# Attention: the last query block's copy, normalisation and store moved into the start of the next head group

A Trainium2 kernel in raw Bass, reviewed for correctness before it was run.

## The reference

~~~python
import numpy as np
import jax
import jax.numpy as jnp
def _softmax(x, axis=-1):
    return jax.nn.softmax(x, axis=axis)
def _gelu(x):
    return jax.nn.gelu(x, approximate=True)
def _silu(x):
    return jax.nn.silu(x)
def _sigmoid(x):
    return jax.nn.sigmoid(x)
def _layernorm(x, axis=-1, eps=1e-05):
    m = jnp.mean(x, axis=axis, keepdims=True)
    v = jnp.var(x, axis=axis, keepdims=True)
    return (x - m) / jnp.sqrt(v + eps)
def _scatter_add(tgt, idx, src, axis=0):
    return tgt.at[idx].add(src)
def _segment_sum(src, seg, n):
    return jax.ops.segment_sum(src, seg, n)
kernel_name = 'mk_xattn_ffn_d1_seqx_r2_95a615'
def setup_inputs(seed: int=0):
    np.random.seed(seed)
    _w = jnp.asarray
    def _rec_inputs():
        import jax
        import jax.numpy as jnp
        _rk = jax.random.key(seed)
        x = 4.136e-05 + 0.9999 * jax.random.normal(jax.random.fold_in(_rk, 1), (1, 4096, 512), jnp.float32)
        _lenS = 4096 - jax.random.randint(jax.random.fold_in(_rk, 7), (1,), 0, max(1, 4096 // 4) + 1, jnp.int32)
        _lenS2 = 3202 - jax.random.randint(jax.random.fold_in(_rk, 8), (1,), 0, max(1, 3202 // 4) + 1, jnp.int32)
        _ctx_1024P = jax.random.normal(jax.random.fold_in(_rk, 11), (1, 16, 512), jnp.float32)
        _ctx_1024c = jax.random.dirichlet(jax.random.fold_in(_rk, 511), 0.3 * jnp.ones((16,), jnp.float32), (1, 3202))
        _ctx_1024t = jnp.einsum('bsk,bkd->bsd', _ctx_1024c, _ctx_1024P)
        _ctx_1024t = _ctx_1024t * jax.lax.rsqrt(jnp.mean(jnp.square(_ctx_1024t)) + 1e-12) * 0.953939
        ctx_1024 = 7.22013e-05 + 1.00017 * (_ctx_1024t + 0.3 * jax.random.normal(jax.random.fold_in(_rk, 611), (1, 3202, 512), jnp.float32))
        return (x, ctx_1024)
    x, ctx_1024 = _rec_inputs()
    def _L0_xattn_setup():
        import jax, jax.numpy as jnp
        import numpy as np
        B, L_Q, L_KV, D, H = (4, 1024, 1024, 512, 16)
        key = jax.random.key(seed)
        ks = jax.random.split(key, 11)
        s = 0.02
        return {'kv': jax.random.normal(ks[0], (B, L_KV, D), dtype=jnp.float32), 'q': jax.random.normal(ks[1], (B, L_Q, D), dtype=jnp.float32), 'Wq': jax.random.normal(ks[2], (D, D), dtype=jnp.float32) * s, 'bq': jnp.zeros((D,), dtype=jnp.float32), 'Wk': jax.random.normal(ks[3], (D, D), dtype=jnp.float32) * s, 'bk': jnp.zeros((D,), dtype=jnp.float32), 'Wv': jax.random.normal(ks[4], (D, D), dtype=jnp.float32) * s, 'bv': jnp.zeros((D,), dtype=jnp.float32), 'Wo': jax.random.normal(ks[5], (D, D), dtype=jnp.float32) * s, 'bo': jnp.zeros((D,), dtype=jnp.float32)}
    _L0_xattn_all = _L0_xattn_setup()
    _L0_xattn_in = {k: v for k, v in _L0_xattn_all.items() if k in ('Wq', 'bq', 'Wk', 'bk', 'Wv', 'bv', 'Wo', 'bo')}
    del _L0_xattn_all
    def _L0_ffn_setup():
        import jax, jax.numpy as jnp
        import numpy as np
        B, S, D, H, M, E, K = (8, 1024, 512, 1024, 64, 8, 2)
        EH = H // 2
        def _layernorm(x, g, b, eps=1e-05):
            mu = jnp.mean(x, axis=-1, keepdims=True)
            var = jnp.var(x, axis=-1, keepdims=True)
            return (x - mu) * jax.lax.rsqrt(var + eps) * g + b
        key = jax.random.key(seed)
        ks = jax.random.split(key, 16)
        sc = lambda *shape: 1.0 / np.sqrt(shape[0])
        return {'inputs_embeds': jax.random.normal(ks[0], (B, S, D), jnp.float32), 'W_enc': jax.random.normal(ks[1], (D, H), jnp.float32) * sc(D), 'b_enc': jnp.zeros((H,), jnp.float32), 'W_s2c': jax.random.normal(ks[2], (H, M), jnp.float32) * sc(H), 'b_s2c': jnp.zeros((M,), jnp.float32), 'Wr': jax.random.normal(ks[3], (M, E), jnp.float32) * sc(M), 'br': jnp.zeros((E,), jnp.float32), 'W1': jax.random.normal(ks[4], (E, M, EH), jnp.float32) * sc(M), 'b1': jnp.zeros((E, EH), jnp.float32), 'W2': jax.random.normal(ks[5], (E, EH, M), jnp.float32) * sc(EH), 'b2': jnp.zeros((E, M), jnp.float32), 'W_c2s': jax.random.normal(ks[6], (M, H), jnp.float32) * sc(M), 'b_c2s': jnp.zeros((H,), jnp.float32), 'W_dec': jax.random.normal(ks[7], (H, D), jnp.float32) * sc(H), 'b_dec': jnp.zeros((D,), jnp.float32), 'ln_g': jnp.ones((D,), jnp.float32), 'ln_b': jnp.zeros((D,), jnp.float32)}
    _L0_ffn_all = _L0_ffn_setup()
    _L0_ffn_in = {k: v for k, v in _L0_ffn_all.items() if k in ('W_enc', 'b_enc', 'W_s2c', 'b_s2c', 'Wr', 'br', 'W1', 'b1', 'W2', 'b2', 'W_c2s', 'b_c2s', 'W_dec', 'b_dec', 'ln_g', 'ln_b')}
    del _L0_ffn_all
    return {'x': x, 'ctx_1024': ctx_1024, 'L0_xattn_Wq': _L0_xattn_in['Wq'], 'L0_xattn_bq': _L0_xattn_in['bq'], 'L0_xattn_Wk': _L0_xattn_in['Wk'], 'L0_xattn_bk': _L0_xattn_in['bk'], 'L0_xattn_Wv': _L0_xattn_in['Wv'], 'L0_xattn_bv': _L0_xattn_in['bv'], 'L0_xattn_Wo': _L0_xattn_in['Wo'], 'L0_xattn_bo': _L0_xattn_in['bo'], 'L0_ffn_W_enc': _L0_ffn_in['W_enc'], 'L0_ffn_b_enc': _L0_ffn_in['b_enc'], 'L0_ffn_W_s2c': _L0_ffn_in['W_s2c'], 'L0_ffn_b_s2c': _L0_ffn_in['b_s2c'], 'L0_ffn_Wr': _L0_ffn_in['Wr'], 'L0_ffn_br': _L0_ffn_in['br'], 'L0_ffn_W1': _L0_ffn_in['W1'], 'L0_ffn_b1': _L0_ffn_in['b1'], 'L0_ffn_W2': _L0_ffn_in['W2'], 'L0_ffn_b2': _L0_ffn_in['b2'], 'L0_ffn_W_c2s': _L0_ffn_in['W_c2s'], 'L0_ffn_b_c2s': _L0_ffn_in['b_c2s'], 'L0_ffn_W_dec': _L0_ffn_in['W_dec'], 'L0_ffn_b_dec': _L0_ffn_in['b_dec'], 'L0_ffn_ln_g': _L0_ffn_in['ln_g'], 'L0_ffn_ln_b': _L0_ffn_in['ln_b']}
def reference(x, ctx_1024, L0_xattn_Wq, L0_xattn_bq, L0_xattn_Wk, L0_xattn_bk, L0_xattn_Wv, L0_xattn_bv, L0_xattn_Wo, L0_xattn_bo, L0_ffn_W_enc, L0_ffn_b_enc, L0_ffn_W_s2c, L0_ffn_b_s2c, L0_ffn_Wr, L0_ffn_br, L0_ffn_W1, L0_ffn_b1, L0_ffn_W2, L0_ffn_b2, L0_ffn_W_c2s, L0_ffn_b_c2s, L0_ffn_W_dec, L0_ffn_b_dec, L0_ffn_ln_g, L0_ffn_ln_b):
    import jax
    import jax.numpy as jnp
    def _L0_xattn_ref(kv, q, Wq, bq, Wk, bk, Wv, bv, Wo, bo):
        import jax, jax.numpy as jnp
        import numpy as np
        B, L_Q, L_KV, D, H = (4, 1024, 1024, 512, 16)
        Bb, Lkv, Dm = kv.shape
        Lq = q.shape[1]
        hd = Dm // H
        scale = hd ** (-0.5)
        qh = (q @ Wq.T + bq).reshape(Bb, Lq, H, hd).transpose(0, 2, 1, 3)
        kh = (kv @ Wk.T + bk).reshape(Bb, Lkv, H, hd).transpose(0, 2, 1, 3)
        vh = (kv @ Wv.T + bv).reshape(Bb, Lkv, H, hd).transpose(0, 2, 1, 3)
        scores = jnp.einsum('bhqd,bhkd->bhqk', qh, kh) * scale
        mask = jnp.arange(Lkv)[None, :] <= jnp.arange(Lq)[:, None]
        scores = jnp.where(mask[None, None], scores, -jnp.inf)
        attn = jax.nn.softmax(scores, axis=-1)
        out = jnp.einsum('bhqk,bhkd->bhqd', attn, vh)
        out = out.transpose(0, 2, 1, 3).reshape(Bb, Lq, Dm)
        return out @ Wo.T + bo
    def _L0_ffn_ref(inputs_embeds, W_enc, b_enc, W_s2c, b_s2c, Wr, br, W1, b1, W2, b2, W_c2s, b_c2s, W_dec, b_dec, ln_g, ln_b):
        import jax, jax.numpy as jnp
        import numpy as np
        B, S, D, H, M, E, K = (8, 1024, 512, 1024, 64, 8, 2)
        EH = H // 2
        def _layernorm(x, g, b, eps=1e-05):
            mu = jnp.mean(x, axis=-1, keepdims=True)
            var = jnp.var(x, axis=-1, keepdims=True)
            return (x - mu) * jax.lax.rsqrt(var + eps) * g + b
        b, s, d = inputs_embeds.shape
        spikes_enc = jax.nn.sigmoid(inputs_embeds @ W_enc + b_enc)
        flat = spikes_enc.reshape(b * s, -1)
        cont = flat @ W_s2c + b_s2c
        probs = jax.nn.softmax(cont @ Wr + br, axis=-1)
        topk_w, topk_idx = jax.lax.top_k(probs, K)
        topk_w = topk_w / jnp.sum(topk_w, axis=-1, keepdims=True)
        gate = jnp.sum(jax.nn.one_hot(topk_idx, E, dtype=cont.dtype) * topk_w[..., None], axis=1)
        h = jax.nn.relu(jnp.einsum('tm,emh->eth', cont, W1) + b1[:, None, :])
        y = jnp.einsum('eth,ehm->etm', h, W2) + b2[:, None, :]
        expert_out = jnp.einsum('etm,te->tm', y, gate)
        spikes_moe = jax.nn.sigmoid(expert_out @ W_c2s + b_c2s)
        spikes_moe = spikes_moe.reshape(b, s, -1)
        decoded = spikes_moe @ W_dec + b_dec
        return _layernorm(decoded, ln_g, ln_b)
    x = x + _L0_xattn_ref(ctx_1024, _layernorm(x, axis=-1), L0_xattn_Wq, L0_xattn_bq, L0_xattn_Wk, L0_xattn_bk, L0_xattn_Wv, L0_xattn_bv, L0_xattn_Wo, L0_xattn_bo)
    x = x + _L0_ffn_ref(_layernorm(x, axis=-1), L0_ffn_W_enc, L0_ffn_b_enc, L0_ffn_W_s2c, L0_ffn_b_s2c, L0_ffn_Wr, L0_ffn_br, L0_ffn_W1, L0_ffn_b1, L0_ffn_W2, L0_ffn_b2, L0_ffn_W_c2s, L0_ffn_b_c2s, L0_ffn_W_dec, L0_ffn_b_dec, L0_ffn_ln_g, L0_ffn_ln_b)
    return x
_drawn_inputs = setup_inputs
def setup_inputs(seed=0):
    import zlib
    import numpy as np
    out = dict(_drawn_inputs(seed))
    spreads = {'L0_xattn_bq': (0.0, 0.8),
     'L0_xattn_bk': (0.0, 0.8),
     'L0_xattn_bv': (0.0, 0.1),
     'L0_xattn_bo': (0.0, 0.1),
     'L0_ffn_b_enc': (0.0, 0.665),
     'L0_ffn_b_s2c': (0.0, 0.1),
     'L0_ffn_br': (0.0, 0.1),
     'L0_ffn_b1': (0.0, 0.488),
     'L0_ffn_b2': (0.0, 0.375),
     'L0_ffn_b_c2s': (0.0, 0.1),
     'L0_ffn_b_dec': (0.0, 0.1),
     'L0_ffn_ln_g': (1.0, 0.2),
     'L0_ffn_ln_b': (0.0, 0.1)}
    factors = {'L0_xattn_Wq': 8.0, 'L0_xattn_Wk': 8.0}
    for name, (base, spread) in spreads.items():
        noise = np.random.default_rng([zlib.crc32(name.encode()), seed]).standard_normal(out[name].shape)
        drawn = base * np.exp(spread * noise) if base else spread * noise
        out[name] = jnp.asarray(drawn.astype(out[name].dtype))
    for name, factor in factors.items():
        out[name] = (out[name] * factor).astype(out[name].dtype)
    return out
~~~

## The kernel before

This version passed the check below.

Parts that the change does not touch are left out, as marked.

~~~python
from contextlib import ExitStack
import concourse.bass as bass
from concourse import mybir
F32 = mybir.dt.float32
F32R = mybir.dt.float32r
BF16 = mybir.dt.bfloat16
ALU = mybir.AluOpType
ACT = mybir.ActivationFunctionType
AX_X = mybir.AxisListType.X
P = 128
BLK = 512
NQ = 4096
NK = 3202
NK_PAD = 3584
D = 512
DC = D // P
H = 16
HD = 32
HG = P // HD
NG = H // HG
SCALE = HD ** -0.5
EPS = 1e-5
QB = NQ // BLK
KB = NK_PAD // BLK
KT = -(-NK // P)
K_LAST = NK - (KT - 1) * P
MASKED = -1e30
FH = 1024
FC = FH // P
M = 64
E = 8
EH = 512
EC = EH // P
# ... lines 34 to 42 left out
class Tools:
    def __init__(self, nc, ctx):
        self.nc, self.ctx = nc, ctx
    def sb(self, name, shape, dt=F32):
        return self.ctx.enter_context(self.nc.sbuf_tensor(name, shape, dt))
    def banks(self, n, name):
        return [self.ctx.enter_context(self.nc.psum_tensor(f"{name}{i}", [P, BLK], F32)) for i in range(n)]
    def sem(self, name):
        return self.ctx.enter_context(self.nc.semaphore(name))
def project_keys_values(nc, ctxT, wkT, wvT, bk, bv, kT_hi, kT_lo, v_dram):
    ctx = ExitStack()
    with ctx:
# ... lines 55 to 76 left out
        JOBS = 2 * DC
        PAIRS = (KB - 1) // 2
# ... lines 79 to 86 left out
        with nc.Block() as block:
# ... lines 88 to 99 left out
            def _(pool):
                pool.dma_start(bk_col[:, :], bk).then_inc(bias_loaded, 16)
                pool.dma_start(bv_all[:, :], bv.partition_broadcast(P)).then_inc(bias_loaded, 16)
                def store(b, u, before, more):
                    cols = bass.ds(b * BLK, BLK)
                    pool.wait_ge(bank_free, 4 + JOBS * b + DC)
                    pool.dma_start(kT_hi[:, cols].rearrange("(c p) n -> p c n", p=P), as_f32(k_hi[:, u])).then_inc(k_stored[u], 16)
                    pool.dma_start(kT_lo[:, cols].rearrange("(c p) n -> p c n", p=P), as_f32(k_lo[:, u])).then_inc(k_stored[u], 16)
                    pool.wait_ge(bank_free, 4 + JOBS * b + 2 * DC)
                    pool.dma_start(v_dram[cols, :].rearrange("(t p) n -> p t n", p=P), v_out[:, u]).then_inc(v_stored[u], 16)
                blocks(pool, store)
                for u in range(2):
# ... lines 112 to 184 left out
def project_queries(nc, x, wqT, bq, ident, neg_half, eps, qT_hi, qT_lo):
    ctx = ExitStack()
    with ctx:
# ... lines 188 to 212 left out
        PAIRS = QB // 2 - 1
# ... lines 214 to 223 left out
        with nc.Block() as block:
            @block.sync
            def _(sp):
                sp.dma_start(w_in[:, :, :], wqT.rearrange("(c p) n -> p c n", p=P)).then_inc(w_loaded, 16)
                def process(b, u, before, prepare_next):
                    if prepare_next:
                        hold(sp, xn_ready, 4 * b, passed)
                        sp.dma_start(x_in[:, 1 - u], x[bass.ds((b + 1) * BLK, BLK), :].rearrange(
                            "(t p) n -> p t n", p=P)).then_inc(x_loaded[1 - u], 16)
                def first(b, u, before):
                    sp.dma_start(x_in[:, 0], x[0:BLK, :].rearrange("(t p) n -> p t n", p=P)).then_inc(x_loaded[0], 16)
                blocks(sp, first, process)
            @block.gpsimd
            def _(pool):
# ... lines 238 to 243 left out
                def process(b, u, before, prepare_next):
# ... lines 245 to 247 left out
                    pool.wait_ge(q_lo_ready, 4 + DC * (b + 1))
                    pool.dma_start(qT_hi[:, cols].rearrange("(c p) n -> p c n", p=P), as_f32(q_hi[:, u])).then_inc(q_stored[u], 16)
                    pool.dma_start(qT_lo[:, cols].rearrange("(c p) n -> p c n", p=P), as_f32(q_lo[:, u])).then_inc(q_stored[u], 16)
                blocks(pool, prepare, process)
                for u in range(2):
# ... lines 253 to 272 left out
            def _(dve):
                def normalise_stats(b, u):
# ... lines 275 to 277 left out
                    for k in range(4):
                        dve.bn_aggr(mean_var[:, u, k], stats[:, u, k]).then_inc(mv_ready, 1)
                def normalise(b, u):
                    dve.wait_ge(rstd_ready, b + 1)
                    for k in range(4):
# ... lines 283 to 288 left out
                def q_low(b, u, n):
                    dve.wait_ge(q_hi_ready, DC * b + n + 1)
                    dve.scalar_tensor_tensor(q_lo[:, u, n], bank[n][:, :], bq_col[:, n:n + 1], as_f32(q_hi[:, u, n]),
                                             ALU.add, ALU.subtract).then_inc(q_lo_ready, 1)
                def first(b, u, before):
                    dve.sem_inc(q_lo_ready, 4)
                    dve.wait_ge(x_loaded[0], 16)
                    normalise_stats(0, 0)
                    normalise(0, 0)
                    low_parts(0, 0)
                    dve.wait_ge(w_hi_ready, 1)
                    dve.tensor_tensor(wq_lo[:, :, :], w_in[:, :, :], as_f32(wq_hi[:, :, :]), ALU.subtract).then_inc(w_lo_ready, 1)
                    dve.wait_ge(bias_loaded, 16)
                def process(b, u, before, prepare_next):
# ... lines 303 to 306 left out
                    if prepare_next:
                        normalise(b + 1, 1 - u)
                    q_low(b, u, 1)
                    q_low(b, u, 2)
                    if prepare_next:
                        low_parts(b + 1, 1 - u)
                    q_low(b, u, 3)
                blocks(dve, first, process)
            @block.tensor
            def _(pe):
# ... lines 317 to 323 left out
                def process(b, u, before, prepare_next):
                    for n in range(DC):
# ... lines 326 to 331 left out
                        for c in range(DC):
                            cols = slice(n * P, (n + 1) * P)
                            for k, (w, xx) in enumerate(((wq_hi, xT_hi), (wq_hi, xT_lo), (wq_lo, xT_hi))):
                                mm = pe.matmul(bank[n][:, :], w[:, c, cols], xx[:, u, c],
                                               start=(c == 0 and k == 0), stop=(c == DC - 1 and k == 2))
                        mm.then_inc(job_done, 1)
                blocks(pe, prepare, process)
R_HI, R_MID, R_LO, R_MAX = 0, HD, 2 * HD, 3 * HD
R_END = R_MAX + 2 * HG
SLOTS = 5
QBUFS = 4
S_RING, M_RING = 3, 3
PARTS = 8
# ... lines 345 to 348 left out
STEPS = [(j, kt) for j in range(QB) for kt in range(key_tiles(j))]
ST = len(STEPS)
FIRST_STEP = [STEPS.index((j, 0)) for j in range(QB)] + [ST]
def pool_sums(j, kt):
    if j == 0 or kt >= key_tiles(j) - 2:
        return False
    return kt % 3 != 2 if j < QB - 1 else kt % 2 == 1 or kt == 0
def pool_adds(j, kt):
    return pool_sums(j, kt) and kt != 0
PO = sum(pool_adds(j, kt) for j, kt in STEPS)
PO_BEFORE = [sum(pool_adds(j, kt) for j, kt in STEPS[:s]) for s in range(ST + 1)]
def max_units(j):
    units = []
    for r in range(4):
        seen = min((4 * j + r + 1) * P, NK)
        for h in range(HG):
            for c in range(key_chunks(j)):
                n = min(BLK, seen - c * BLK)
                first_masked = (4 * j + r) * P - c * BLK
                masked = min(P, n - first_masked) if first_masked < n else 0
                units.append((r, h, c, n, first_masked, masked))
    return units
UNITS = [max_units(j) for j in range(QB)]
NU = sum(map(len, UNITS))
UNITS_BEFORE = [sum(map(len, UNITS[:j])) for j in range(QB + 1)]
LEAD_BLOCKS = 3
def max_jobs():
    jobs = []
    for j in range(QB):
        for i in range(len(UNITS[j])):
            if j > 0 and i == (0 if j == LEAD_BLOCKS else 3):
                jobs.append((j - 1, None))
            jobs.append((j, i))
    return jobs + [(QB - 1, None)]
MAX_JOBS = max_jobs()
FIRST_LEAD = MAX_JOBS.index((0, None)) + 1
LEAD = MAX_JOBS.index((LEAD_BLOCKS - 1, None))
W_SCORES, W_VALUES = 1, 0.8
PIECES = (0, 1, 2, "values", 3, "denominators")
def plan(first, last):
    t, at = 0, []
    for j, kt in STEPS:
        width = (BLK - max(0, kt - 4 * j) * P) / BLK
        at.append([])
        for piece in PIECES:
            at[-1].append(t)
            if isinstance(piece, int):
                t += W_SCORES * width
            elif piece == "values" or not pool_sums(j, kt):
                t += W_VALUES * width
    jobs = []
    for q in range(FIRST_LEAD if first else LEAD, len(MAX_JOBS)):
        j = MAX_JOBS[q][0]
        release = at[min(FIRST_STEP[j - QBUFS + 1] + 3, ST - 1)][0] if j >= QBUFS - 1 and MAX_JOBS[q][1] is not None else 0
        jobs.append((0, q, release, at[max(0, FIRST_STEP[j] - 3)][0]))
    if not last:
        for q in range(LEAD):
            j = MAX_JOBS[q][0]
# ... lines 407 to 413 left out
    for s in range(ST):
        steps.append([])
        for piece in range(len(PIECES)):
            steps[-1].append([])
            while n < len(jobs) and (when[n] <= at[s][piece] or (s == ST - 1 and piece == len(PIECES) - 1)):
                steps[-1][-1].append(jobs[n][:2])
                n += 1
    return steps
PLANS = {(first, last): plan(first, last) for first, last in ((True, False), (False, False), (False, True))}
def attend(nc, qT_hi, qT_lo, kT_hi, kT_lo, v_dram, aT, ident_b, mask, maskT, head_rows, load_weights):
    ctx = ExitStack()
    with ctx:
# ... lines 426 to 435 left out
        o_sb, den_sb = t.sb("o_sb", [P, 2, BLK]), t.sb("den_sb", [P, 2, BLK])
        rden, a_out = t.sb("rden", [P, BLK]), t.sb("a_out", [P, 2, BLK])
        s_bank, m_bank = t.banks(S_RING, "s_bank"), t.banks(M_RING, "m_bank")
        [o_bank] = t.banks(1, "o_bank")
# ... lines 440 to 451 left out
        pool_added = t.sem("pool_added")
        block_done, block_copied = t.sem("block_done"), t.sem("block_copied")
        rden_ready, a_ready = t.sem("rden_ready"), t.sem("a_ready")
        a_stored = [t.sem("a_stored0"), t.sem("a_stored1")]
        TILES = HG * ST
        def groups(eng, body):
# ... lines 458 to 461 left out
        with nc.Block() as block:
            @block.sync
            def _(sp):
                def load_q(g, j):
                    for row, src in ((R_HI, qT_hi), (R_MID, qT_lo), (R_LO, qT_hi)):
                        sp.dma_start(as_f32(q_sb[j % QBUFS][row:row + HD, :, :]),
                                     src[bass.ds(g * P, P), j * BLK:(j + 1) * BLK].rearrange("(h d) n -> d h n", d=HD)
                                     ).then_inc(q_loaded[j % QBUFS], 16)
                def load_k(g, c):
                    n = min(BLK, KT * P - c * BLK)
                    for row, src in ((R_HI, kT_hi), (R_MID, kT_hi), (R_LO, kT_lo)):
                        sp.dma_start(as_f32(k_sb[row:row + HD, :, c * BLK:c * BLK + n]),
                                     src[bass.ds(g * P, P), c * BLK:c * BLK + n].rearrange("(h d) n -> d h n", d=HD)
                                     ).then_inc(k_loaded[c], 16)
                def load_v(g, c):
                    n = min(BLK, KT * P - c * BLK)
                    sp.dma_start(v_sb[:, 4 * c:4 * c + n // P, :],
                                 v_dram[c * BLK:c * BLK + n, bass.ds(g * P, P)].rearrange("(t p) n -> p t n", p=P)
                                 ).then_inc(v_loaded[c], 16)
                def body(g, first, last):
                    if first:
                        for c in range(KB):
                            if c < QBUFS:
                                load_q(0, c)
                            load_k(0, c)
                            load_v(0, c)
                        load_weights(sp)
                    else:
                        hold(sp, s_done, TILES * g, passed)
                        load_q(g, QBUFS - 1)
                    for j in range(QBUFS, QB):
                        hold(sp, s_done, TILES * g + HG * FIRST_STEP[j - QBUFS + 1], passed)
                        load_q(g, j)
                    if not last:
                        for c in range(KB):
                            if c < QBUFS - 1:
                                hold(sp, s_done, TILES * g + HG * FIRST_STEP[c + QBUFS + 1], passed)
                                load_q(g + 1, c)
                            through = FIRST_STEP[QB - 1] + min(4 * c + 4, KT)
                            hold(sp, s_done, TILES * g + HG * through, passed)
                            load_k(g + 1, c)
                            hold(sp, p_used, ST * g + through, passed)
                            load_v(g + 1, c)
                groups(sp, body)
            @block.gpsimd
            def _(pool):
                pool.memset(ones[:, :], 1.0).then_inc(const_ready, 1)
                def body(g, first, last):
                    for s, (j, kt) in enumerate(STEPS):
                        if not pool_adds(j, kt):
                            continue
                        if kt == 1:
                            reach(pool, block_done, (QB - 1) * g + max(0, j - 2))
                        reach(pool, exp_done, TILES * g + HG * (s + 1))
                        reach(pool, pool_added, PO * g + PO_BEFORE[s])
                        q0 = max(0, kt - 4 * j) * P
                        total = part_sum[:, j % 2, :, q0:]
                        pool.tensor_tensor(total, pT[:, (s - 1) % SLOTS, :, q0:] if kt == 1 else total,
                                           pT[:, s % SLOTS, :, q0:], ALU.add).then_inc(pool_added, 1)
                groups(pool, body)
            @block.scalar
            def _(act):
                def body(g, first, last):
                    def copy_block(j):
                        if j == 0:
                            reach(act, p_used, ST * g + key_tiles(0))
                        else:
                            reach(act, block_done, (QB - 1) * g + j)
                        reach(act, a_ready, QB * g + j - 1)
                        act.activation(o_sb[:, j % 2], o_bank[:, :], ACT.Copy).then_inc(block_copied, 1)
                        act.activation(den_sb[:, j % 2], den_bank[:, :], ACT.Copy).then_inc(block_copied, 1)
                    def store_block(j):
                        reach(act, a_ready, QB * g + j + 1)
                        act.dma_start(aT[bass.ds(g * P, P), j * BLK:(j + 1) * BLK], a_out[:, j % 2]).then_inc(a_stored[j % 2], 16)
                    def max_to_rows(ahead, j):
                        reach(act, maxT_done, QB * (g + ahead) + j + 1)
                        rows = slice(R_MAX, R_END)
                        bank = m_bank[MAX_JOBS.index((j, None)) % M_RING]
                        src = bank[rows, :].unsqueeze(1).to_broadcast([R_END - R_MAX, HG, BLK])
                        act.activation(q_sb[j % QBUFS][rows, :, :], src, ACT.Copy).then_inc(max_rows, 1)
                    def transposed_maxima(jobs):
                        for ahead, q in jobs:
                            if MAX_JOBS[q][1] is None:
                                max_to_rows(ahead, MAX_JOBS[q][0])
                    steps = PLANS[first, last]
                    if first:
                        max_to_rows(0, 0)
                    for s, (j, kt) in enumerate(STEPS):
                        q0 = max(0, kt - 4 * j) * P
                        rows = P if kt < KT - 1 else K_LAST
                        reach(act, p_used, ST * g + s + 1 - SLOTS)
                        reach(act, pool_added, PO * g + (PO_BEFORE[s - SLOTS + 1 + (STEPS[s - SLOTS][1] == 0)] if s >= SLOTS else 0))
                        for jobs, h in zip(steps[s], PIECES):
                            transposed_maxima(jobs)
                            if not isinstance(h, int):
                                continue
                            reach(act, s_done, TILES * g + HG * s + h + 1)
                            act.activation(pT[0:rows, s % SLOTS, h, q0:], s_bank[(HG * s + h) % S_RING][0:rows, q0:],
                                           ACT.Exp, scale=SCALE).then_inc(exp_done, 1)
                        if kt == 0 and j > 0:
                            copy_block(j - 1)
                        if kt == 7:
                            store_block(j - 1)
                    copy_block(QB - 1)
                    store_block(QB - 1)
                groups(act, body)
                for i in range(2):
                    act.wait_ge(a_stored[i], 16 * NG * QB // 2)
            @block.vector
            def _(dve):
                for h in range(HG):
                    dve.tensor_copy(k_sb[R_MAX:R_END, h, :], head_rows[R_MAX:R_END, h:h + 1].to_broadcast([R_END - R_MAX, KT * P])
                                    ).then_inc(const_ready, 1)
                def body(g, first, last):
                    def take_max(ahead, q):
                        j, i = MAX_JOBS[q]
                        if i is None:
                            return
                        r, h, c, n, _, _ = UNITS[j][i]
                        reach(dve, unit_done, NU * (g + ahead) + UNITS_BEFORE[j] + i + 1)
                        dve.tensor_reduce(row_max[:, j % 2, r, h, c:c + 1], m_bank[q % M_RING][:, 0:n], AX_X, ALU.max
                                          ).then_inc(unit_max, 1)
                        if i == len(UNITS[j]) - 1:
                            negate(ahead, j)
                    def negate(ahead, j):
                        before = QB * (g + ahead) + j
                        reach(dve, unit_max, NU * (g + ahead) + UNITS_BEFORE[j + 1])
                        dve.tensor_reduce(neg_max[:, :, :], row_max[:, j % 2, :, :, 0:key_chunks(j)], AX_X, ALU.max,
                                          negate=True).then_inc(neg_ready, 1)
                        reach(dve, neg_ready, 3 * before + 1)
                        reach(dve, maxT_done, before)
                        dve.tensor_copy(neg_parts[:, :, :, 0], neg_max[:, :, :]).then_inc(neg_ready, 1)
                        reach(dve, neg_ready, 3 * before + 2)
                        dve.tensor_tensor(neg_parts[:, :, :, 1], neg_max[:, :, :], neg_parts[:, :, :, 0], ALU.subtract
                                          ).then_inc(neg_ready, 1)
                    def invert(j, part):
                        if part == 0:
                            reach(dve, block_copied, 2 * (QB * g + j + 1))
                        cols = slice(part * BLK // PARTS, (part + 1) * BLK // PARTS)
                        dve.reciprocal(rden[:, cols], den_sb[:, j % 2, cols]).then_inc(rden_ready, 1)
                    def normalise(j):
                        reach(dve, rden_ready, PARTS * (QB * g + j + 1))
                        reach(dve, a_stored[j % 2], 16 * (QB // 2 * g + j // 2))
                        dve.tensor_tensor(a_out[:, j % 2], o_sb[:, j % 2], rden[:, :], ALU.mult).then_inc(a_ready, 1)
                    if first:
                        for q in range(FIRST_LEAD):
                            take_max(0, q)
                    steps = PLANS[first, last]
                    for s, (j, kt) in enumerate(STEPS):
                        for n, jobs in enumerate(steps[s]):
                            for ahead, q in jobs:
                                take_max(ahead, q)
                            if j > 0 and 0 < kt < 5 and n in (1, 4):
                                invert(j - 1, 2 * (kt - 1) + n // 4)
                        if j > 0 and kt == 5:
                            normalise(j - 1)
                    for part in range(PARTS):
                        invert(QB - 1, part)
                    normalise(QB - 1)
                groups(dve, body)
            @block.tensor
            def _(pe):
                pe.wait_ge(const_ready, 1 + HG)
                def body(g, first, last):
                    def bank_free(ahead, q):
                        if q < M_RING:
                            reach(pe, unit_max, NU * (g + ahead))
                            reach(pe, max_rows, QB * (g + ahead))
                            return
                        j, i = MAX_JOBS[q - M_RING]
                        if i is None:
                            reach(pe, max_rows, QB * (g + ahead) + j + 1)
                        else:
                            reach(pe, unit_max, NU * (g + ahead) + UNITS_BEFORE[j] + i + 1)
                    def job(ahead, q):
                        j, i = MAX_JOBS[q]
                        if i is None:
                            transpose_max(ahead, q, j)
                        else:
                            unit(ahead, q, j, i)
                    def unit(ahead, q, j, i):
                        r, h, c, n, first_masked, masked = UNITS[j][i]
                        if i == 0:
                            reach(pe, q_loaded[j % QBUFS], 48 * (QB // QBUFS * (g + ahead) + j // QBUFS + 1))
                        if c == j and r == 0 and h == 0:
                            reach(pe, k_loaded[c], 48 * (g + ahead + 1))
                        bank_free(ahead, q)
                        out = m_bank[q % M_RING]
                        mm = pe.matmul(out[:, 0:n], q_sb[j % QBUFS][0:R_MAX, h, r * P:(r + 1) * P],
                                       k_sb[0:R_MAX, h, c * BLK:c * BLK + n], start=True, stop=not masked)
                        if masked:
                            mm = pe.matmul(out[:, first_masked:n], ident_b[:, :], mask[:, 0:masked], start=False, stop=True)
                        mm.then_inc(unit_done, 1)
                    def transpose_max(ahead, q, j):
                        reach(pe, neg_ready, 3 * (QB * (g + ahead) + j + 1))
                        bank_free(ahead, q)
                        for r in range(4):
                            mm = pe.matmul(m_bank[q % M_RING][R_MAX:R_END, r * P:(r + 1) * P],
                                           neg_parts[:, r].rearrange("p h k -> p (h k)"), ident_b[:, :], start=True, stop=True)
                        mm.then_inc(maxT_done, 1)
                    def scores(s, h):
                        j, kt = STEPS[s]
                        q0 = max(0, kt - 4 * j) * P
                        if h == 0 and kt == 0:
# ... lines 666 to 674 left out
                    def weigh_values(s):
                        j, kt = STEPS[s]
                        q0 = max(0, kt - 4 * j) * P
                        rows = P if kt < KT - 1 else K_LAST
                        if kt < KT - 1:
                            reach(pe, exp_done, TILES * g + HG * (s + 1))
                        else:
                            hold(pe, exp_done, TILES * g + HG * (s + 1), passed_pe)
                        if kt % 4 == 0 and kt // 4 == j:
# ... lines 684 to 686 left out
                        for h in range(HG):
                            mm = pe.matmul(o_bank[h * HD:(h + 1) * HD, q0:], v_sb[0:rows, kt, h * HD:(h + 1) * HD],
                                           pT[0:rows, s % SLOTS, h, q0:], start=kt == 0, stop=kt == key_tiles(j) - 1)
                        if pool_sums(j, kt):
                            mm.then_inc(p_used, 1)
                    def denominators(s):
                        j, kt = STEPS[s]
                        last_tile = kt == key_tiles(j) - 1
                        if not pool_sums(j, kt):
                            q0 = max(0, kt - 4 * j) * P
                            rows = P if kt < KT - 1 else K_LAST
                            if kt == (2 if j else 0):
                                reach(pe, block_copied, 2 * (QB * g + j))
                            for h in range(HG):
                                mm = pe.matmul(den_bank[h * HD:(h + 1) * HD, q0:], ones[0:rows, :], pT[0:rows, s % SLOTS, h, q0:],
                                               start=kt == (2 if j else 0), stop=j == 0 and last_tile)
                            mm.then_inc(p_used, 1)
                        if last_tile and j > 0:
                            reach(pe, pool_added, PO * g + PO_BEFORE[s + 1])
                            for h in range(HG):
                                mm = pe.matmul(den_bank[h * HD:(h + 1) * HD, :], ones[:, :], part_sum[:, j % 2, h], start=False, stop=True)
                            mm.then_inc(block_done, 1)
                    if first:
                        for q in range(FIRST_LEAD):
                            job(0, q)
                    steps = PLANS[first, last]
                    for s in range(ST):
                        for jobs, piece in zip(steps[s], PIECES):
                            for ahead, q in jobs:
                                job(ahead, q)
                            if isinstance(piece, int):
                                scores(s, piece)
                            elif s and piece == "values":
                                weigh_values(s - 1)
                            elif s:
                                denominators(s - 1)
                    weigh_values(ST - 1)
                    denominators(ST - 1)
                groups(pe, body)
def project_output(nc, x, aT, wo, wo_loaded, bo, ident, neg_half, eps, x1_dram, xT_hi, xT_lo, raw, later_weights):
    ctx = ExitStack()
    with ctx:
# ... lines 729 to 754 left out
        PAIRS = QB // 2 - 1
# ... lines 756 to 771 left out
        PIECE_AFTER = (0, 1, QB - 2, QB - 1)
# ... lines 773 to 775 left out
        with nc.Block() as block:
            @block.sync
            def _(sp):
# ... lines 779 to 783 left out
                def store(b, u, before):
                    rows = bass.ds(b * BLK, BLK)
                    hold(sp, x1_ready, 4 * (b + 1), passed)
                    sp.dma_start(x1_dram[rows, :].rearrange("(t p) n -> p t n", p=P), x1[:, :, :]).then_inc(x1_stored, 16)
                def store_t(b, u, before):
                    cols = bass.ds(b * BLK, BLK)
                    hold(sp, t_lo_ready, DC * (b + 1), passed)
                    sp.dma_start(xT_hi[:, cols].rearrange("(c p) n -> p c n", p=P), as_f32(t_hi[:, :, :])).then_inc(t_stored, 16)
                    sp.dma_start(xT_lo[:, cols].rearrange("(c p) n -> p c n", p=P), as_f32(t_lo[:, :, :])).then_inc(t_stored, 16)
                    if isinstance(b, int) and b in PIECE_AFTER[:-1]:
                        load_piece(PIECE_AFTER.index(b) + 1)
                def load(b, u, before):
                    hold(sp, a_lo_ready, DC * (b - 1), passed)
                    cols = bass.ds(b * BLK, BLK)
                    sp.dma_start(a_in[:, u], aT[:, cols].rearrange("(c p) n -> p c n", p=P)).then_inc(a_loaded[u], 16)
                    hold(sp, x1_ready, 4 * (b - 1), passed)
                    sp.dma_start(x_in[:, u], x[cols, :].rearrange("(t p) n -> p t n", p=P)).then_inc(x_loaded[u], 16)
                    if isinstance(b, int) and b == 2:
                        load_piece(0)
# ... lines 803 to 826 left out
            def _(pool):
                pool.wait_ge(bias_loaded, 16)
                def split(b, u, before):
# ... lines 830 to 833 left out
                    for k in range(4):
                        pool.tensor_tensor(x_in[:, u, k], x_in[:, u, k], bo_all[:, :], ALU.add).then_inc(xb_ready, 1)
                def invert(b, u, before):
                    pool.wait_ge(mv_ready, 4 * (b + 1))
                    pool.tensor_tensor(var_eps[:, u], mean_var[:, u, :, 1], eps[:, :], ALU.add).then_inc(eps_ready, 1)
                    pool.wait_ge(eps_ready, b + 1)
                    pool.tensor_tensor(rstd[:, u], var_eps[:, u], neg_half[:, 0:4], ALU.pow).then_inc(rstd_ready, 1)
                blocks(pool, split, invert, nothing)
            @block.vector
            def _(dve):
                dve.wait_ge(w_hi_ready, 1)
                dve.tensor_tensor(wo[:, DC:2 * DC, :], raw[:, :, :], as_f32(wo[:, 0:DC, :]), ALU.subtract).then_inc(w_lo_ready, 1)
                def residual(b, u, before):
# ... lines 847 to 860 left out
                    if isinstance(b, int) and b in (0, QB - 1):
                        normalise(b, u)
                def normalise(b, u):
                    dve.wait_ge(rstd_ready, b + 1)
                    for k in range(4):
                        dve.tensor_scalar(xn[:, u, k], x1[:, k], mean_var[:, u, k, 0:1], rstd[:, u, k:k + 1],
                                          ALU.subtract, ALU.mult).then_inc(xn_ready, 1)
                def behind(b, u, before):
                    for c in range(DC):
                        dve.wait_ge(t_hi_ready, DC * b + c + 1)
                        dve.tensor_tensor(t_lo[:, c], tbank[c][:, :], as_f32(t_hi[:, c]), ALU.subtract).then_inc(t_lo_ready, 1)
                    if not isinstance(b, int) or b < QB - 2:
                        normalise(b + 1, 1 - u)
                    if isinstance(b, int) and b in PIECE_AFTER:
                        n = PIECE_AFTER.index(b)
# ... lines 876 to 901 left out
PAIR = E // 2
GATE_AT = 2 * EC + 4
JOBS = FC + E * EC + PAIR + FC
RING = 4
AHEAD = 5
assert JOBS % RING == 0
def ring_jobs(last):
    jobs = [("enc", m) for m in range(AHEAD, FC)] + [("next", 0)]
    for k in range(E * EC):
# ... lines 911 to 915 left out
RING_JOBS = {last: ring_jobs(last) for last in (False, True)}
PLACE = {last: {job: AHEAD + n for n, job in enumerate(jobs)} for last, jobs in RING_JOBS.items()}
assert len(RING_JOBS[False]) == JOBS
def feed_forward(nc, xT_hi, xT_lo, x1_dram, w, we_hi, we_lo, wd_hi, wd_lo, w1_parts, hT, ident, neg_half, eps, out):
    ctx = ExitStack()
    with ctx:
# ... lines 922 to 977 left out
        SMALL_LOADS = 16
        ROUTE = 20
        with nc.Block() as block:
            @block.sync
            def _(sp):
                def load_x(b, u):
                    cols = bass.ds(b * BLK, BLK)
                    hold(sp, s_used, FC * (b - 1), passed)
                    sp.dma_start(as_f32(x_hi[:, u]), xT_hi[:, cols].rearrange("(c p) n -> p c n", p=P)).then_inc(x_loaded[u], 16)
                    sp.dma_start(as_f32(x_lo[:, u]), xT_lo[:, cols].rearrange("(c p) n -> p c n", p=P)).then_inc(x_loaded[u], 16)
                def load(b, u, before, last):
                    if not last:
                        load_x(b + 1, 1 - u)
# ... lines 991 to 1004 left out
            def _(pool):
# ... lines 1006 to 1013 left out
                pool.wait_ge(const_ready, 2)
                def body(b, u, before, last):
                    pool.wait_ge(x1_loaded, 16 * (b + 1))
                    for k in range(4):
# ... lines 1018 to 1024 left out
                    pool.wait_ge(out_ready, 4 * (b + 1))
                    pool.dma_start(out[bass.ds(b * BLK, BLK), :].rearrange("(t p) n -> p t n", p=P), y[:, :, :]).then_inc(out_stored, 16)
                blocks(pool, body)
                pool.wait_ge(out_stored, 16 * QB)
            @block.scalar
            def _(act):
# ... lines 1031 to 1036 left out
                for n, stage in enumerate((y, hT)):
                    for top in (0, M):
                        act.dma_start(stage[top:top + M, :, :], w["W1"][n * E // 2:(n + 1) * E // 2].rearrange("e m n -> m e n")
                                      ).then_inc(w1_loaded[n], 16)
                def body(b, u, before, last):
                    def spikes_in(block, m, src):
                        reach(act, s_used, FC * (block - 1) + m + 1)
# ... lines 1044 to 1077 left out
            def _(dve):
# ... lines 1079 to 1087 left out
                dve.wait_ge(small_loaded, 16 * SMALL_LOADS)
                def body(b, u, before, last):
                    dve.wait_ge(c_hi_ready, b + 1)
                    dve.scalar_tensor_tensor(c_parts[:, 1], acc[0][:, :], bs_col[:, 0:1], as_f32(c_parts[:, 0]),
# ... lines 1092 to 1131 left out
                    for p in range(PAIR):
                        dve.wait_ge(h_used, 2 + EC * (PAIR * b + p + 1))
                        dve.wait_ge(ring_free, RING + JOBS * b + PLACE[last]["gate", p] + 1)
                        reach(dve, moe_ready, (PAIR - 1) * b + max(0, p - 1))
                        dst = moe if p == 0 else y_gated
# ... lines 1137 to 1141 left out
                    for m in range(FC):
                        dve.wait_ge(ring_free, RING + JOBS * b + PLACE[last]["c2s", m] + 1)
                        dve.wait_ge(sp_used, FC * b + m + 1)
                        dve.tensor_copy(sp_hi[:, m % 2], sp_f[:, m % 2]).then_inc(sp_hi_ready, 1)
# ... lines 1146 to 1175 left out
            def _(pe):
# ... lines 1177 to 1179 left out
                def encode(dst, m, u):
# ... lines 1181 to 1185 left out
                    mm.then_inc(ring_done, 1)
                def body(b, u, before, last):
                    def bank(job):
                        n = PLACE[last][job]
# ... lines 1190 to 1224 left out
                    def expert_out(q):
                        p, c = q // EC, q % EC
                        pe.wait_ge(ring_free, RING + JOBS * b + PLACE[last]["w1", 2 * q + 1] + 1)
                        if c == 0:
                            reach(pe, gated, PAIR * b + max(0, p - 1))
# ... lines 1230 to 1287 left out
def decoder_layer(nc, a):
    ctx = ExitStack()
    with ctx:
        t = Tools(nc, ctx)
        def scratch(name, shape, dt):
            return nc.dram_tensor(name, shape, dt, kind="Internal").ap()
# ... lines 1294 to 1348 left out
def kernel(**inputs):
# ... lines 1350 to 1366 left out
    dram = {n: nc.dram_tensor(f"in_{n}", v.shape, mybir.dt.from_np(v.dtype), kind="ExternalInput").ap() for n, v in arrays.items()}
    dram["out"] = nc.dram_tensor("out_rows", (NQ, D), F32, kind="ExternalOutput").ap()
# ... lines 1369 to 1372 left out
~~~

## The change

At the end of each head group, ScalarE and VectorE drained the last query block (copy out of PSUM, reciprocal, multiply, store) before the next group's first step. The new version treats that block as block -1 of the following group. It copies the block after the first step's exponentials, spreads the eight reciprocal parts over block 0's remaining steps, normalises at block 1's first step and stores two steps later. Only the last group keeps a drain at its end, so the engines should run from group to group without a gap.

~~~diff
--- before.py
+++ after.py
@@ -522,18 +522,21 @@
             @block.scalar
             def _(act):
                 def body(g, first, last):
                     def copy_block(j):
-                        if j == 0:
+                        if j < 0:
+                            reach(act, block_done, (QB - 1) * g)
+                        elif j == 0:
                             reach(act, p_used, ST * g + key_tiles(0))
                         else:
                             reach(act, block_done, (QB - 1) * g + j)
                         reach(act, a_ready, QB * g + j - 1)
                         act.activation(o_sb[:, j % 2], o_bank[:, :], ACT.Copy).then_inc(block_copied, 1)
                         act.activation(den_sb[:, j % 2], den_bank[:, :], ACT.Copy).then_inc(block_copied, 1)
                     def store_block(j):
                         reach(act, a_ready, QB * g + j + 1)
-                        act.dma_start(aT[bass.ds(g * P, P), j * BLK:(j + 1) * BLK], a_out[:, j % 2]).then_inc(a_stored[j % 2], 16)
+                        rows, cols = (g if j >= 0 else g - 1) * P, slice(j % QB * BLK, (j % QB + 1) * BLK)
+                        act.dma_start(aT[bass.ds(rows, P), cols], a_out[:, j % 2]).then_inc(a_stored[j % 2], 16)
                     def max_to_rows(ahead, j):
                         reach(act, maxT_done, QB * (g + ahead) + j + 1)
                         rows = slice(R_MAX, R_END)
                         bank = m_bank[MAX_JOBS.index((j, None)) % M_RING]
@@ -557,14 +560,15 @@
                                 continue
                             reach(act, s_done, TILES * g + HG * s + h + 1)
                             act.activation(pT[0:rows, s % SLOTS, h, q0:], s_bank[(HG * s + h) % S_RING][0:rows, q0:],
                                            ACT.Exp, scale=SCALE).then_inc(exp_done, 1)
-                        if kt == 0 and j > 0:
+                        if kt == 0 and (j > 0 or not first):
                             copy_block(j - 1)
-                        if kt == 7:
-                            store_block(j - 1)
-                    copy_block(QB - 1)
-                    store_block(QB - 1)
+                        if kt == 7 or (j == 1 and kt == 2 and not first):
+                            store_block(j - 1 if kt == 7 else -1)
+                    if last:
+                        copy_block(QB - 1)
+                        store_block(QB - 1)
                 groups(act, body)
                 for i in range(2):
                     act.wait_ge(a_stored[i], 16 * NG * QB // 2)
             @block.vector
@@ -612,13 +616,18 @@
                             for ahead, q in jobs:
                                 take_max(ahead, q)
                             if j > 0 and 0 < kt < 5 and n in (1, 4):
                                 invert(j - 1, 2 * (kt - 1) + n // 4)
+                            if j == 0 and kt > 0 and not first and n in (0, 2, 4) and 3 * (kt - 1) + n // 2 < PARTS:
+                                invert(-1, 3 * (kt - 1) + n // 2)
                         if j > 0 and kt == 5:
                             normalise(j - 1)
-                    for part in range(PARTS):
-                        invert(QB - 1, part)
-                    normalise(QB - 1)
+                        if j == 1 and kt == 0 and not first:
+                            normalise(-1)
+                    if last:
+                        for part in range(PARTS):
+                            invert(QB - 1, part)
+                        normalise(QB - 1)
                 groups(dve, body)
             @block.tensor
             def _(pe):
                 pe.wait_ge(const_ready, 1 + HG)
~~~

## The check

The check is the build for the chip, then a run in the instruction-level simulator with its race detector on. The run must end, and the outputs must be finite and agree with the reference within bounds. The ways it can end:

A. it passes
B. a data race: two accesses to the same memory (SBUF, PSUM or DRAM) that nothing orders, a PSUM bank conflict among them
C. a semaphore race: a wait that different increments can meet, or an increment or clear that is not ordered with a wait and can change what the wait sees
D. deadlock or hang: instructions wait on each other for ever, whether the build finds the cycle, the simulator stops, or the run times out
E. NaN or inf turns up in an output or on the way
F. wrong values: finite, but they differ from the reference by more than the check allows
G. a read of memory that was never written or still holds another tile's data, or an access out of bounds
H. the build refuses the kernel: no space, an operand or instruction that the hardware rules do not allow, or a check of the builder such as low-precision accumulation
I. the chip stops the program with an error

## The review, before the run

**Indices for j = -1.** With QB = 8, block 7 uses parity 1 and `-1 % 2` is 1, so `o_sb`, `den_sb`, `a_out` and `a_stored` keep their slots. In `store_block`, `j % QB * BLK` gives columns 3584 to 4096, and the row start is `(g - 1) * P`. Both match the old store.

**Counts, old g-1 and j=7 against new g and j=-1.**
- `block_done`: seven increments per group, so `(QB - 1) * g` means every earlier group is complete.
- `a_ready` in `copy_block`: 8g-2, which is normalise(5), the last reader of slot 1. Same value as before.
- `block_copied` in `invert`: 16g. Same.
- `rden_ready` in `normalise`: 64g. Same.
- `a_stored[1]`: `-1 // 2` is -1, so the wait is 16(4g-1), the old 16(4(g-1)+3).
- Stores per group are 7, 8, 8 and 9, which is 32 in total and 16 per parity. This meets the final wait.

**Reciprocal parts.** `3 * (kt - 1) + n // 2` gives 0–2, 3–5, then 6 and 7 for kt 1 to 3. The guard drops part 8, so all eight parts run exactly once before `normalise(-1)`.

**o_bank and den_bank.** This order is newly important. Previously the copy preceded the next group's exponentials on ScalarE, so `exp_done` alone protected the banks. Now it follows step 0's exponentials.
- `den_bank` is covered by `reach(pe, block_copied, 2 * (QB * g + j))`, which applies at j=0, kt=0.
- `o_bank` needs a similar wait in `weigh_values`, inside three lines not shown. One line for the V load plus a kt==0 wait on `block_copied` fits that space. A wait limited to j>0 would now be a race.

**Slot reuse after the shift.** `copy_block(0)` waits for `a_ready` 8g-1, which is normalise(6), the last reader of slot 0. `copy_block(1)` waits for 8g, which is `normalise(-1)`. `normalise(1)` at block 2 waits for 16·4g on `a_stored[1]`, so the deferred store has landed. Two stores on one semaphore are never in flight together.

**rden, the least trusted place.** There is one buffer.
- `invert(-1)` is ordered after normalise(6): `store_block(6)` waits on `a_ready` earlier on ScalarE than `copy_block(-1)`.
- `invert(0, 0)` at (1,1) follows `normalise(-1)` at (1,0). Its `block_copied` wait comes from `copy_block(0)`, which waits only for 8g-1, and `store_block(-1)` now comes later. The old ScalarE chain therefore no longer orders this read before the overwrite.
- What remains is a write after read on VectorE alone. The Trainium skill's VectorE page describes in-order issue with a drain after each op, and warns of stale read-after-write. The reverse direction is safe in such a queue: the earlier multiply has consumed `rden` before the later reciprocal can write it.
- The reciprocal's write over the previous reciprocal's write is ordered by the `rden_ready` wait in `normalise(-1)`.
- A detector that demands a semaphore even for same-engine write after read would report it.

**Deadlock.**
- TensorE blocks at step 1 "values" until `copy_block(-1)`. That copy needs step 0's scores and the previous group's final `block_done`, both earlier in TensorE's program.
- VectorE blocks in `invert(-1, 0)` after taking every max job of step 0 and of step 1 piece 0, so the three max banks cannot starve step 0.
- `store_block(-1)` at (1,2) waits for VectorE's (1,0), whose jobs need only earlier ScalarE work.
- `copy_block(0)` does not depend on `normalise(-1)`.

**First and last groups.** The `not first` guards match on ScalarE and VectorE, and so do the `last` tails. No memory is read before it is written.

**Numerics and build.** The arithmetic is unchanged and no tile or semaphore is added. `b - 1` is already used in loop expressions, so `(g - 1) * P` should lower; its smallest value is 0 at g=1.

Chances: A 0.69, B 0.20, C 0.02, D 0.03, E 0.005, F 0.02, G 0.01, H 0.02, I 0.005.

Forecast: A

## The result

The version failed with a data race.

~~~text
RaceCondition: Single-core race (core 0)
WRITE(rden) without proper synchronization with prior op READ(rden) which is DVE instruction #1019, but this WRITE is only synchronized with DVE instructions through #1016.
Prior Instruction I-10885 : DVE TensorTensor wait:S[a_stored1]>=R[DVE_tmp_10882] out=[dt.float32@a_out_set+512:[[1024, 128], [1, 512]]] in=[dt.float32@o_sb_set+512:[[1024, 128], [1, 512]], dt.float32@rden_set:[[512, 128], [1, 512]]] op=AluOpType.mult  update:S[a_ready]++1
Current Instruction I-10895 : DVE Reciprocal wait:S[block_copied]>=R[DVE_tmp_10892] out=[dt.float32@rden_set:[[512, 128], [1, 64]]] in=[dt.float32@den_sb_set:[[1024, 128], [1, 64]]]  update:S[rden_ready]++1
~~~

## The repair

A later version passed the same check. Against the failing version:

~~~diff
--- before.py
+++ after.py
@@ -595,18 +595,19 @@
                         reach(dve, neg_ready, 3 * before + 1)
                         reach(dve, maxT_done, before)
                         dve.tensor_copy(neg_parts[:, :, :, 0], neg_max[:, :, :]).then_inc(neg_ready, 1)
                         reach(dve, neg_ready, 3 * before + 2)
                         dve.tensor_tensor(neg_parts[:, :, :, 1], neg_max[:, :, :], neg_parts[:, :, :, 0], ALU.subtract
                                           ).then_inc(neg_ready, 1)
                     def invert(j, part):
                         if part == 0:
                             reach(dve, block_copied, 2 * (QB * g + j + 1))
+                            reach(dve, a_ready, QB * g + j)
                         cols = slice(part * BLK // PARTS, (part + 1) * BLK // PARTS)
                         dve.reciprocal(rden[:, cols], den_sb[:, j % 2, cols]).then_inc(rden_ready, 1)
                     def normalise(j):
                         reach(dve, rden_ready, PARTS * (QB * g + j + 1))
                         reach(dve, a_stored[j % 2], 16 * (QB // 2 * g + j // 2))
                         dve.tensor_tensor(a_out[:, j % 2], o_sb[:, j % 2], rden[:, :], ALU.mult).then_inc(a_ready, 1)
                     if first:
                         for q in range(FIRST_LEAD):
                             take_max(0, q)
~~~

## Why

The fault is a write-after-read on the single buffer `rden`, across the new block boundary, in groups where `first` is false.

**Which trip.** The earlier operation reads `rden` and writes `a_out_set+512`, which is slot 1, so it is a `normalise` of odd parity. The later one writes 64 columns from the start of `rden` and reads the start of `den_sb`, which is slot 0. It is therefore part 0 of an `invert` of even parity.

Four pairs fit: -1 then 0, 1 then 2, 3 then 4, 5 then 6. The last three stay ordered through ScalarE. For example, `store_block(1)` at block 2, kt 7, waits for `a_ready` 8g+2, and it precedes `copy_block(2)` at block 3, kt 0. Only `normalise(-1)` then `invert(0, 0)` is open.

**The missing path.**
- At step (1,0) VectorE issues `normalise(-1)`, which raises `a_ready` to 8g when it completes.
- At step (1,1) it issues `invert(0, 0)`, whose only wait is `reach(dve, block_copied, 2 * (QB * g + j + 1))`, that is 16g+2.
- ScalarE delivers 16g+2 from `copy_block(0)` at (1,0). That call waits for `reach(act, a_ready, QB * g + j - 1)`, that is 8g-1, which `normalise(6)` of the previous group already supplied.
- ScalarE's wait for 8g is in `store_block(-1)` at (1,2), after that copy.

So `block_copied` can reach 16g+2 without the multiply having finished. This is why the tool credits the write with VectorE only through #1016 while the read is #1019.

Before the change, `store_block(QB - 1)` at the end of group g-1 waited for 8(g-1)+8 = 8g. It stood ahead of `copy_block(0)` of group g in ScalarE's program, so the `block_copied` wait implied that the read was done. Moving the store past the next copy removed an ordering that no line stated.

**The repair.** The single added line, `reach(dve, a_ready, QB * g + j)` under `part == 0`, is the whole repair. For j = 0 it waits for 8g, which is exactly the completion of `normalise(-1)`. Parts 1 to 7 follow part 0 on the same engine.

For j = -1 it waits for 8g-1, and for j > 0 for the preceding `normalise`. Those cases were already ordered through ScalarE, so there it only states the order directly. It adds no cycle, because the awaited multiply is earlier in VectorE's own program.

It is a real semaphore edge from the read to the write, so it cures the race as the checker defines it. The passing run also shows that the check finds nothing else, including in `o_bank`, `den_bank` and the shifted store. Putting `store_block(-1)` ahead of `copy_block(0)` should restore the old path, at the price of a ScalarE stall (not run).

The evidence does not settle which wait supplied the credit up to #1016.

## On a chip

Nothing shown establishes harm on a chip: both operations are in one in-order VectorE queue, and the later write would have to overtake the earlier read. The Trainium skill's page "VectorE: DVE Perf Modes" measures stale data for a same-engine read after write, says that an operation that is not held may start before the previous one has drained, and gives no measurement of a write after read between two instructions. Harm therefore looks unlikely but is not excluded.

## The review in hindsight

The review found the exact place and the lost path: "The old ScalarE chain therefore no longer orders this read before the overwrite." It also wrote that a detector demanding a semaphore for a same-engine write after read "would report it". It then closed the suspicion and forecast A, with 0.20 on B.

The wrong step is "The reverse direction is safe in such a queue". That answers what the silicon would probably do, while the check is decided by the race detector. Having named the other possibility, the forecast still took the detector, without evidence, to count VectorE's program order as synchronisation. Between two instructions, the skill page it leaned on measures read after write and not the reverse, warns that the drain is not a visibility fence, and says an operation that is not held may start earlier.

The code gave a hint before any run. VectorE already waits on its own semaphores, as in `reach(dve, rden_ready, PARTS * (QB * g + j + 1))` and `reach(dve, neg_ready, 3 * before + 1)`, so program order on that engine is not relied on there, although both of these order a read after a write. In the version that passed, the `rden` reuse did have a full semaphore path. Having shown that the change cut that path for 8g and that nothing replaced it, the review should have put most of the weight on B.

Its other closures, from `o_bank` to the store counts, agree with the passing run.

## What to carry to other kernels

When a wait is moved later on one engine, list every buffer whose reuse elsewhere was ordered only through it, and compute the value still guaranteed at each reuse; here `copy_block(0)` guaranteed 8g-1 where 8g was needed. Under this check a single-buffered tile written and read by VectorE still needs a semaphore path or an explicit drain between the last read and the next write, because this race detector did not accept program order on VectorE. State such an order at the point of reuse, so that rescheduling another engine cannot remove it.
